# Batched decoder layer with self-attention, cross-attention and a quantised feed-forward

A Trainium2 kernel in raw Bass, and a series of changes to it. Each change is traced through the code, then its result is given.

The kernel runs sixteen batches through a software pipeline: body i prepares batch i+1, does self-attention for batch i, cross-attention for batch i-1, and the second layer norm, feed-forward and output of batch i-2. Each engine runs its own copy of the body, in 32 steps on the Tensor, Scalar and Vector engines, with bodies 2 to 14 in a hardware loop and the others unrolled. The Tensor engine fills two score banks, two transpose banks, two output banks and two projection banks, and `UNITS` fixes the step and the alternating bank of each projection. Scalar does exponentials and copies, Vector does maxima, residual sums and norms, Pool does residual biases, bf16 splits and inverse deviations, and the sync queue moves the data of each batch. Counting semaphores, whose thresholds are computed from the batch or head number, order every shared buffer, including the single `ln_t` and the single `y_out`.

## The inputs

The reference program's inputs, by name, type and shape:

~~~text
x: float32 [16, 256, 256]
ctx_1024: float32 [16, 256, 256]
L0_attn_W_attn: float32 [256, 768]
L0_attn_b_attn: float32 [768]
L0_attn_W_proj: float32 [256, 256]
L0_attn_b_proj: float32 [256]
L0_xattn_Wq: float32 [256, 1024]
L0_xattn_bq: float32 [1024]
L0_xattn_Wk: float32 [256, 1024]
L0_xattn_bk: float32 [1024]
L0_xattn_Wv: float32 [256, 1024]
L0_xattn_bv: float32 [1024]
L0_xattn_Wo: float32 [1024, 256]
L0_xattn_bo: float32 [256]
L0_ffn_weight_q: int8 [256, 256]
L0_ffn_weight_scale: float32 [256]
L0_ffn_bias: float32 [256]
~~~

## The kernel

This version passes the check below.

~~~python
from contextlib import ExitStack
import numpy as np
import concourse.bass as bass
from concourse import mybir
NB, T, C = 16, 256, 256
P = 128
QT = T // P
KC = C // P
H = 16
D1 = C // H
D2 = 64
N2 = H * D2
SC = P + T
STEPS = 2 * H
SLOTS = 6
EPS = 1e-5
QEPS = 1e-6
ROUND = 12582912.0
BIG = 3.0e38
ROPE_BASE = 10000.0
Q_PARTS = (0, 0, 0, 1, 1, 2)
K_PARTS = (0, 1, 2, 0, 1, 0)
PRODUCTS = ((0, 0), (0, 1), (1, 0))
UNITS = [
    (0, "q0", -1), (1, "q1", -1), (2, "q2", -1), (3, "q3", -1), (4, "k0", -1), (5, "o2", -2),
    (6, "k1", -1), (7, "k2", -1), (8, "k3", -1), (9, "v0", -1), (10, "v1", -1), (11, "v2", -1),
    (12, "v3", -1), (13, "xT", 1), (14, "qq", 1), (15, "kk", 1), (17, "xqT", -2), (19, "vv", 1),
    (20, "ffn", -2), (23, "o1", 0), (25, "ctxT", 0), (28, "x1T", 0),
]
LOOP_FROM, LOOP_TO = 2, NB - 1
OUT_USES = 2 + H // 2
def there(b):
    return not isinstance(b, int) or 0 <= b < NB
def head_of(i, t):
    if t < 0:
        i, t = i - 1, t + STEPS
    b = i if t < H else i - 1
    if not there(b):
        return None
    if isinstance(i, int) and i == 0:
        count = t
    elif isinstance(i, int) and i == NB:
        count = STEPS * NB - 2 * H + t
    else:
        count = STEPS * i + (t - H)
    return (1, b, t, count) if t < H else (2, b, t - H, count)
def out_use(i, t):
    if t < 0:
        i, t = i - 1, t + STEPS
    if t < H:
        use = t // 8 if isinstance(i, int) and i == 0 else OUT_USES * i + (t // 8 - 8)
        return use, t % 8 == 0, t % 8 == 7
    p = (t - H) // 2
    use = OUT_USES * NB - 8 + p if isinstance(i, int) and i == NB else OUT_USES * i + (p - 6)
    return use, t % 2 == 0, t % 2 == 1
def out_parity(t):
    t %= STEPS
    return (t // 8 if t < H else (t - H) // 2) % 2
def uses_before(i, n):
    before = sum(there(j + o) for j in range(-1, i) for m, (_, _, o) in enumerate(UNITS) if m % 2 == n % 2)
    return before + sum(there(i + UNITS[m][2]) for m in range(n % 2, n, 2))
def bank_use(i, what, back=0):
    n = [u[1] for u in UNITS].index(what)
    if isinstance(i, int):
        return n % 2, uses_before(i - back, n)
    per_body = len(UNITS) // 2
    first = uses_before(LOOP_FROM - back, n)
    assert uses_before(LOOP_FROM + 1 - back, n) - first == per_body
    return n % 2, per_body * i + (first - per_body * LOOP_FROM)
def units_at(i, t):
    return [what for step, what, off in UNITS if step == t and there(i + off)]
def wait(engine, sem, value):
    if isinstance(value, int) and value <= 0:
        return
    engine.wait_ge(sem, value)
def build(nc, x, ctx_in, w_attn, bqk, bqk_swapped, bv1, w_proj, b_proj, wq, bq, wk, bk, wv, bv, wo, bo,
          wf, wf_scale, bf, ident_in, rel_in, mask_in, rope_in, rope_col_in, out):
    f32, f32r, bf16, i8 = mybir.dt.float32, mybir.dt.float32r, mybir.dt.bfloat16, mybir.dt.int8
    ACT = mybir.ActivationFunctionType
    ALU = mybir.AluOpType
    AX = mybir.AxisListType
    start = 2 ** (-2 ** (-(np.log2(H) - 3)))
    slopes = [float(np.float32(start * start ** h)) for h in range(H)]
    with ExitStack() as stack:
        def sb(name, shape, dt=f32):
            return stack.enter_context(nc.sbuf_tensor(name, shape, dt))
        def bank(name):
            return stack.enter_context(nc.psum_tensor(name, [P, 512], f32))
        def sem(name):
            return stack.enter_context(nc.semaphore(name))
        w1_hl = [sb(f"w1_{n}", [P, KC, 3 * C], f32r) for n in "hl"]
        wq_hl = [sb(f"wq_{n}", [P, KC, N2], f32r) for n in "hl"]
        wk_hl = [sb(f"wk_{n}", [P, KC, N2], f32r) for n in "hl"]
        wv_hl = [sb(f"wv_{n}", [P, KC, N2], f32r) for n in "hl"]
        rope_col = sb("rope_col", [P, 2, 4])
        bqk_c = sb("bqk_c", [P, 2, 4])
        bqk_t = sb("bqk_t", [P, 2, 4])
        bqk_r = sb("bqk_r", [P, 4])
        bv1_b = sb("bv1_b", [P, C])
        wp = sb("wp", [P, KC, C])
        bp_b = sb("bp_b", [P, C])
        bq_c = sb("bq_c", [P, N2 // P])
        bk_c = sb("bk_c", [P, N2 // P])
        bv_b = sb("bv_b", [P, N2])
        wo_s = sb("wo_s", [P, N2 // P, C])
        bo_b = sb("bo_b", [P, C])
        wf_w = sb("wf_w", [P, KC, C // 4], mybir.dt.int32)
        wfT = sb("wfT", [P, KC, C], bf16)
        ws_b = sb("ws_b", [P, C])
        bf_b = sb("bf_b", [P, C])
        ident = sb("ident", [P, P])
        ident_b = sb("ident_b", [P, P], bf16)
        mask1 = sb("mask1", [P, T])
        alibi = sb("alibi", [P, H, T])
        minus_half = sb("minus_half", [P, QT])
        x_in = sb("x_in", [P, QT, C])
        c_in = sb("c_in", [P, QT, C])
        xT_hl = [sb(f"xT_{n}", [P, KC, T], f32r) for n in "hl"]
        qk1 = sb("qk1", [P, 4, T])
        parts = sb("parts", [P, 3, 4, T], bf16)
        q_st = sb("q_st", [SLOTS * D1, H, T], bf16)
        k_st = sb("k_st", [SLOTS * D1, H, T], bf16)
        v1 = sb("v1", [P, QT, H // 2, 64])
        resid1 = sb("resid1", [P, QT, C])
        y1T = sb("y1T", [P, KC, T])
        x1 = sb("x1", [P, QT, C])
        x1T_hl = [sb(f"x1T_{n}", [P, KC, T], f32r) for n in "hl"]
        cT_hl = [sb(f"cT_{n}", [P, KC, T], f32r) for n in "hl"]
        q2 = sb("q2", [P, H // 2, T])
        k2 = sb("k2", [P, H // 2, T])
        v2 = sb("v2", [P, QT, N2])
        y2T = sb("y2T", [P, H // 2, T])
        w1 = alibi[:, 0:6].rearrange("p (k n) t -> p k (n t)", k=KC)
        w1r = alibi[:, 6:10].rearrange("p (k n) t -> p k (n t)", k=KC)
        rope = alibi[:, 10:14].rearrange("p (k n) t -> p k (n t)", k=KC)
        rope_t = y2T[:, 0:4].rearrange("p (k n) t -> p k (n t)", k=KC)
        rel, mask2 = y2T[:, 4], y2T[:, 5]
        wq_raw, wk_raw = (a[:].rearrange("p (k n) t -> p k (n t)", k=KC) for a in (q2, k2))
        wv_raw = v2
        resid2 = sb("resid2", [P, QT, C])
        x2 = sb("x2", [P, QT, C])
        resid3 = x2
        xq = sb("xq", [P, QT, C], bf16)
        xqT = sb("xqT", [P, KC, T], bf16)
        y_out = sb("y_out", [P, QT, C])
        x_div = y_out
        amax = sb("amax", [P, QT])
        x_inv = sb("x_inv", [P, QT])
        x_scale = sb("x_scale", [P, QT])
        ln_t = sb("ln_t", [P, QT, C])
        ln_s = [sb(f"ln_s{n}", [P, QT, 6]) for n in range(3)]
        ln_mv = [sb(f"ln_mv{n}", [P, QT, 2]) for n in range(3)]
        ln_v = [sb(f"ln_v{n}", [P, QT]) for n in range(3)]
        ln_r = [sb(f"ln_r{n}", [P, QT]) for n in range(3)]
        masked = sb("masked", [P, 2, SC])
        neg_max = sb("neg_max", [P, 2, 2])
        probs = sb("probs", [P, 2, SC])
        probsT = sb("probsT", [P, 4, SC])
        sums = sb("sums", [P, 2, H, QT])
        recip_h = sb("recip_h", [P, 2, QT, 8])
        recip = sb("recip", [P, 2, QT, P])
        recipT = recip[:].rearrange("p o q d -> p o (q d)")
        wf_b = probs[:, 0, 0:KC * C // 2].bitcast(bf16).rearrange("p (k c) -> p k c", k=KC)
        parts_dram = nc.dram_tensor("parts_dram", (3, 4, P, T), bf16, kind="Internal").ap()
        score_bank = [bank(f"score_bank{n}") for n in range(2)]
        probsT_bank = [bank(f"probsT_bank{n}") for n in range(2)]
        out_bank = [bank(f"out_bank{n}") for n in range(2)]
        proj_bank = [bank(f"proj_bank{n}") for n in range(2)]
        loaded_first = sem("loaded_first")
        loaded_rest = sem("loaded_rest")
        setup_pool = sem("setup_pool")
        setup_dve = sem("setup_dve")
        wf_turned = sem("wf_turned")
        setup_act = sem("setup_act")
        waited = sem("waited")
        x_loaded = sem("x_loaded")
        c_loaded = sem("c_loaded")
        parts_ready = sem("parts_ready")
        parts_stored = sem("parts_stored")
        stacks_loaded = sem("stacks_loaded")
        resid1_ready = sem("resid1_ready")
        resid2_ready = sem("resid2_ready")
        resid3_ready = sem("resid3_ready")
        scale_steps = sem("scale_steps")
        high_ready = sem("high_ready")
        xT_high = sem("xT_high")
        xq_steps = sem("xq_steps")
        acc_ready = sem("acc_ready")
        ln_steps = [sem(f"ln_steps{n}") for n in range(3)]
        ln_dev = [sem(f"ln_dev{n}") for n in range(3)]
        out_stored = sem("out_stored")
        scores_ready = sem("scores_ready")
        max_ready = sem("max_ready")
        probs_ready = sem("probs_ready")
        turned = sem("turned")
        turned_copied = sem("turned_copied")
        pv_done = sem("pv_done")
        recip_h_ready = sem("recip_h_ready")
        recip_ready = sem("recip_ready")
        out_full = sem("out_full")
        recipT_ready = sem("recipT_ready")
        out_taken = sem("out_taken")
        proj_full = [sem(f"proj_full{n}") for n in range(2)]
        proj_taken = [sem(f"proj_taken{n}") for n in range(2)]
        FIRST_LOADS, REST_LOADS = 10, 13
        FIRST_SETUP = 5
        SETUP = FIRST_SETUP + 2 + H + 3
        LN_VECTOR = 5
        block = stack.enter_context(nc.Block())
        def bodies(engine, body, after_first=lambda: None):
            body(-1)
            after_first()
            for i in range(LOOP_FROM):
                body(i)
            with engine.Fori(LOOP_FROM, LOOP_TO) as i:
                body(i)
            for i in range(LOOP_TO, NB + 2):
                body(i)
        def wait_alone(engine, sem, value):
            engine.wait_ge(sem, value)
            if not isinstance(value, int):
                engine.sem_inc(waited, 1)
        def wait_taken(engine, i, what, back=0):
            n, before = bank_use(i, what, back)
            wait_alone(engine, proj_taken[n], before + 1)
        def tiles(ap):
            return ap.rearrange("(t p) c -> p t c", p=P)
        @block.sync
        def _(sp):
            for dst, src in (
                (ident[:], ident_in), (w1, tiles(w_attn)), (rope, rope_in.partition_broadcast(P)),
                (rope_col[:], rope_col_in), (bqk_c[:, 0], bqk), (bqk_c[:, 1], bqk_swapped),
                (bv1_b[:], bv1.partition_broadcast(P)), (bp_b[:], b_proj.partition_broadcast(P)),
                (mask1[:], mask_in[0]), (wp[:], tiles(w_proj)),
            ):
                sp.dma_start(dst, src).then_inc(loaded_first, 16)
            def body(i):
                if there(i + 1):
                    if there(i):
                        wait_taken(sp, i, "xT", back=1)
                        sp.wait_ge(resid1_ready, i + 1)
                    sp.dma_start(x_in[:], tiles(x[i + 1])).then_inc(x_loaded, 16)
                if there(i):
                    if there(i - 1):
                        wait_taken(sp, i, "ctxT", back=1)
                    sp.dma_start(c_in[:], tiles(ctx_in[i])).then_inc(c_loaded, 16)
                if there(i + 1):
                    wait_alone(sp, parts_ready, 4 * (i + 1) + 4)
                    if there(i):
                        wait_alone(sp, stacks_loaded, 16 * 2 * SLOTS * (i + 1))
                    sp.dma_start(parts_dram.rearrange("l c p t -> p (l c) t"),
                                 parts[:].rearrange("p l c t -> p (l c) t")).then_inc(parts_stored, 16)
                    wait_alone(sp, parts_stored, 16 * (i + 1) + 16)
                    if there(i):
                        sp.wait_ge(scores_ready, head_of(i, H - 1)[3] + 1)
                    for s in range(SLOTS):
                        for st, part, c in ((q_st, Q_PARTS[s], 0), (k_st, K_PARTS[s], KC)):
                            sp.dma_start(
                                st[s * D1:(s + 1) * D1],
                                parts_dram[part, c:c + KC].rearrange("c (h d) t -> d (c h) t", d=D1),
                            ).then_inc(stacks_loaded, 16)
                if there(i - 2):
                    sp.wait_ge(ln_steps[2], LN_VECTOR * (i - 2) + LN_VECTOR)
                    sp.dma_start(tiles(out[i - 2]), y_out[:]).then_inc(out_stored, 16)
            bodies(sp, body)
            sp.wait_ge(out_stored, 16 * NB + 16)
            sp.wait_ge(parts_stored, 16 * NB)
        @block.gpsimd
        def _(pool):
            pool.sem_inc(out_stored, 16)
            nc.gpsimd.memset(minus_half[:], -0.5)
            nc.gpsimd.memset(v1[:], 0.0).then_inc(setup_pool, 1)
            pool.wait_ge(setup_pool, 1)
            pool.wait_ge(loaded_first, 16 * FIRST_LOADS)
            def deviation(n, b):
                wait_alone(pool, ln_steps[n], LN_VECTOR * b + 3)
                nc.gpsimd.tensor_scalar(ln_v[n][:], ln_mv[n][:, :, 1], EPS, None, ALU.add).then_inc(ln_dev[n], 1)
                pool.wait_ge(ln_dev[n], 2 * b + 1)
                nc.gpsimd.tensor_tensor(ln_r[n][:], ln_v[n][:], minus_half[:], ALU.pow).then_inc(ln_dev[n], 1)
            def body(i):
                if there(i - 2):
                    b = i - 2
                    deviation(1, b)
                    pool.wait_ge(xq_steps, 4 * b + 2)
                    nc.gpsimd.tensor_tensor(resid3[:], x2[:], bf_b[:].unsqueeze(1).to_broadcast([P, QT, C]),
                                            ALU.add).then_inc(resid3_ready, 1)
                if there(i - 1):
                    b = i - 1
                    pool.wait_ge(ln_steps[0], LN_VECTOR * b + 5)
                    wait(pool, ln_steps[1], LN_VECTOR * (b - 1) + 1 if there(b - 1) else 0)
                    nc.gpsimd.tensor_tensor(resid2[:], x1[:], bo_b[:].unsqueeze(1).to_broadcast([P, QT, C]),
                                            ALU.add).then_inc(resid2_ready, 1)
                if there(i + 1):
                    b = i + 1
                    wait_taken(pool, i, "kk")
                    if there(i):
                        wait_alone(pool, parts_stored, 16 * b)
                    nc.gpsimd.tensor_copy(parts[:, 0], qk1[:]).then_inc(parts_ready, 1)
                    pool.wait_ge(parts_ready, 4 * b + 1)
                    nc.gpsimd.tensor_tensor(qk1[:], qk1[:], parts[:, 0], ALU.subtract).then_inc(parts_ready, 1)
                    wait_alone(pool, parts_ready, 4 * b + 2)
                    nc.gpsimd.tensor_copy(parts[:, 1], qk1[:]).then_inc(parts_ready, 1)
                    pool.wait_ge(parts_ready, 4 * b + 3)
                    nc.gpsimd.tensor_tensor(parts[:, 2], qk1[:], parts[:, 1], ALU.subtract).then_inc(parts_ready, 1)
                if there(i - 2):
                    deviation(2, i - 2)
                if there(i):
                    deviation(0, i)
                if there(i + 1):
                    b = i + 1
                    if there(i):
                        pool.wait_ge(ln_steps[0], LN_VECTOR * i + 1)
                    pool.wait_ge(x_loaded, 16 * b + 16)
                    nc.gpsimd.tensor_tensor(resid1[:], x_in[:], bp_b[:].unsqueeze(1).to_broadcast([P, QT, C]),
                                            ALU.add).then_inc(resid1_ready, 1)
            bodies(pool, body, lambda: pool.wait_ge(loaded_rest, 16 * REST_LOADS))
        @block.scalar
        def _(act):
            for dst, src in (
                (wf_w[:], tiles(wf)), (wq_raw, tiles(wq)), (wk_raw, tiles(wk)), (wv_raw[:], tiles(wv)),
                (bq_c[:], bq), (bk_c[:], bk), (bv_b[:], bv.partition_broadcast(P)),
                (wo_s[:], tiles(wo)), (bo_b[:], bo.partition_broadcast(P)),
                (ws_b[:], wf_scale.partition_broadcast(P)), (bf_b[:], bf.partition_broadcast(P)),
                (rel, rel_in), (mask2, mask_in[1]),
            ):
                act.dma_start(dst, src).then_inc(loaded_rest, 16)
            act.wait_ge(loaded_first, 16 * FIRST_LOADS)
            nc.scalar.copy(w1_hl[0][:, :, 2 * C:], w1[:, :, 2 * C:]).then_inc(setup_act, 1)
            act.wait_ge(setup_dve, 3)
            nc.scalar.copy(w1_hl[0][:, :, 0:2 * C], w1r).then_inc(setup_act, 1)
            def rest_of_setup():
                act.wait_ge(loaded_rest, 16 * REST_LOADS)
                for (high, _), raw in ((wk_hl, wk_raw), (wv_hl, wv_raw[:]), (wq_hl, wq_raw)):
                    nc.scalar.copy(high[:], raw).then_inc(setup_act, 1)
                act.wait_ge(wf_turned, 1)
                nc.scalar.copy(wfT[:], score_bank[0][:].bitcast(bf16)[:, 0:KC * C].rearrange("p (k o) -> p k o", k=KC)
                               ).then_inc(setup_act, 1)
            def unit(i, what):
                bank_n, before = bank_use(i, what)
                full, taken = proj_full[bank_n], proj_taken[bank_n]
                pb = proj_bank[bank_n]
                if what in ("qq", "kk"):
                    c0 = 0 if what == "qq" else KC
                    act.wait_ge(full, before + 1)
                    wait(act, parts_ready, 4 * (i + 1))
                    for c in range(KC):
                        done = nc.scalar.activation(qk1[:, c0 + c], pb[:, c * T:(c + 1) * T], ACT.Identity,
                                                    bias=bqk_r[:, c0 + c:c0 + c + 1])
                    done.then_inc(taken, 1)
                elif what in ("ctxT", "x1T"):
                    act.wait_ge(full, before + 1)
                    dst = cT_hl[0] if what == "ctxT" else x1T_hl[0]
                    nc.scalar.copy(dst[:], pb[:].rearrange("p (k t) -> p k t", k=KC)).then_inc(high_ready, 1)
                elif what == "xqT":
                    act.wait_ge(full, before + 1)
                    nc.scalar.copy(xqT[:], pb[:].bitcast(bf16)[:, 0:KC * T].rearrange("p (k t) -> p k t", k=KC)
                                   ).then_inc(taken, 1)
                elif what[0] in "qk":
                    dst, bias = (q2, bq_c) if what[0] == "q" else (k2, bk_c)
                    act.wait_ge(full, before + 1)
                    for n in range(2):
                        p = 2 * int(what[1]) + n
                        done = nc.scalar.activation(dst[:, p], pb[:, n * T:(n + 1) * T], ACT.Identity,
                                                    bias=bias[:, p:p + 1])
                    done.then_inc(taken, 1)
            def body(i):
                for t in range(STEPS):
                    if head := head_of(i, t):
                        kind, _, h, n = head
                        act.wait_ge(max_ready, n + 1)
                        wait(act, turned, n - 1)
                        for q, (lo, hi) in enumerate(((0, P), (P, SC))):
                            done = nc.scalar.activation(probs[:, t % 2, lo:hi], masked[:, t % 2, lo:hi], ACT.Exp,
                                                        bias=neg_max[:, t % 2, q:q + 1], scale=-1.0,
                                                        accum_out=sums[:, kind - 1, h, q:q + 1])
                        done.then_inc(probs_ready, 1)
                    if head := head_of(i, t - 2):
                        use, _, last = out_use(i, t - 2)
                        if last:
                            heads, o = 8 if head[0] == 1 else 2, out_parity(t - 2)
                            act.wait_ge(recip_h_ready, use + 1)
                            wait(act, out_taken, use - 1)
                            nc.scalar.copy(
                                recip[:, o].rearrange("p q (h d) -> p q h d", h=heads),
                                recip_h[:, o, :, 0:heads].unsqueeze(3).to_broadcast([P, QT, heads, P // heads]),
                            ).then_inc(recip_ready, 1)
                    if head_of(i, t - 4):
                        use, _, last = out_use(i, t - 4)
                        if last:
                            act.wait_ge(out_full, use + 1)
                            o = out_parity(t - 4)
                            nc.scalar.copy(recipT[:, o], out_bank[o][:, T:2 * T]).then_inc(recipT_ready, 1)
                    for what in units_at(i, t):
                        unit(i, what)
            bodies(act, body, rest_of_setup)
        @block.vector
        def _(dve):
            dve.wait_ge(setup_pool, 1)
            dve.wait_ge(loaded_first, 16 * FIRST_LOADS)
            for k in range(KC):
                pair = w1[:, k, 0:2 * C].rearrange("p (c two) -> p c two", two=2)
                sin = rope[:, 1].rearrange("p (c two) -> p c two", two=2)
                dst = rope_t[:, k].rearrange("p (c two) -> p c two", two=2)
                for e in range(2):
                    nc.vector.tensor_tensor(dst[:, :, e], pair[:, :, 1 - e], sin[:, :, e], ALU.mult)
                nc.vector.tensor_tensor(w1r[:, k], w1[:, k, 0:2 * C], rope[:, 0], ALU.mult)
            nc.vector.tensor_tensor(bqk_t[:], bqk_c[:], rope_col[:], ALU.mult).then_inc(setup_dve, 1)
            dve.wait_ge(setup_dve, 1)
            nc.vector.tensor_tensor(w1r, w1r, rope_t, ALU.add).then_inc(setup_dve, 1)
            nc.vector.tensor_tensor(bqk_r[:], bqk_t[:, 0], bqk_t[:, 1], ALU.add).then_inc(setup_dve, 1)
            dve.wait_ge(setup_act, 1)
            nc.vector.tensor_tensor(w1_hl[1][:, :, 2 * C:], w1[:, :, 2 * C:], w1_hl[0][:, :, 2 * C:].bitcast(f32),
                                    ALU.subtract).then_inc(setup_dve, 1)
            dve.wait_ge(setup_act, 2)
            dve.wait_ge(setup_dve, 2)
            nc.vector.tensor_tensor(w1_hl[1][:, :, 0:2 * C], w1r, w1_hl[0][:, :, 0:2 * C].bitcast(f32),
                                    ALU.subtract).then_inc(setup_dve, 1)
            def rest_of_setup():
                dve.wait_ge(loaded_rest, 16 * REST_LOADS)
                nc.vector.tensor_copy(ident_b[:], ident[:]).then_inc(setup_dve, 1)
                nc.vector.tensor_copy(wf_b, wf_w[:].bitcast(i8)).then_inc(setup_dve, 1)
                dve.wait_ge(setup_dve, FIRST_SETUP)
                for h in range(H):
                    nc.vector.scalar_tensor_tensor(alibi[:, h], rel, 8.0 * slopes[h], mask2,
                                                   ALU.mult, ALU.add).then_inc(setup_dve, 1)
                for n, ((high, low), raw) in enumerate(((wk_hl, wk_raw), (wv_hl, wv_raw[:]), (wq_hl, wq_raw))):
                    dve.wait_ge(setup_act, 3 + n)
                    nc.vector.tensor_tensor(low[:], raw, high[:].bitcast(f32), ALU.subtract).then_inc(setup_dve, 1)
                dve.wait_ge(setup_dve, SETUP)
            def norm_statistics(n, b):
                s = ln_steps[n]
                for q in range(QT):
                    done = nc.vector.bn_stats(ln_s[n][:, q], ln_t[:, q])
                done.then_inc(s, 1)
                wait_alone(dve, s, LN_VECTOR * b + 1)
                for q in range(QT):
                    nc.vector.bn_aggr(ln_mv[n][:, q], ln_s[n][:, q]).then_inc(s, 1)
            def norm_apply(n, b, dst):
                dve.wait_ge(ln_dev[n], 2 * b + 2)
                for q in range(QT):
                    nc.vector.tensor_scalar(dst[:, q], ln_t[:, q], ln_mv[n][:, q, 0:1], ln_r[n][:, q:q + 1],
                                            ALU.subtract, ALU.mult).then_inc(ln_steps[n], 1)
            def unit(i, what):
                bank_n, before = bank_use(i, what)
                full, taken = proj_full[bank_n], proj_taken[bank_n]
                pb = proj_bank[bank_n]
                halves = pb[:].rearrange("p (q c) -> p q c", q=QT)
                if what == "xT":
                    dve.wait_ge(full, before + 1)
                    nc.vector.tensor_copy(xT_hl[0][:], halves).then_inc(xT_high, 1)
                    dve.wait_ge(xT_high, i + 2)
                    nc.vector.tensor_tensor(xT_hl[1][:], halves, xT_hl[0][:].bitcast(f32), ALU.subtract
                                            ).then_inc(taken, 1)
                elif what in ("ctxT", "x1T"):
                    high, low = cT_hl if what == "ctxT" else x1T_hl
                    dve.wait_ge(high_ready, 2 * i + (1 if what == "ctxT" else 2))
                    nc.vector.tensor_tensor(low[:], halves, high[:].bitcast(f32), ALU.subtract).then_inc(taken, 1)
                elif what == "vv":
                    dve.wait_ge(full, before + 1)
                    for q in range(QT):
                        dst = v1[:, q].rearrange("p j (a d) -> p j a d", d=D1)[:, :, 0:4:3, :]
                        done = nc.vector.tensor_tensor(
                            dst, halves[:, q].rearrange("p (j e d) -> p j e d", e=2, d=D1),
                            bv1_b[:].rearrange("p (j e d) -> p j e d", e=2, d=D1), ALU.add)
                    done.then_inc(taken, 1)
                elif what[0] == "v":
                    n = int(what[1])
                    lo = 512 * (n % 2)
                    dve.wait_ge(full, before + 1)
                    nc.vector.tensor_tensor(v2[:, n // 2, lo:lo + 512], pb[:], bv_b[:, lo:lo + 512], ALU.add
                                            ).then_inc(taken, 1)
                elif what in ("o1", "o2"):
                    n, b, resid, resid_ready = ((0, i, resid1, resid1_ready) if what == "o1" else
                                                (1, i - 2, resid2, resid2_ready))
                    last, of = (2, i - 2) if what == "o1" else (0, i - 1) if there(i - 1) else (2, i - 3)
                    if there(of):
                        wait_alone(dve, ln_steps[last], LN_VECTOR * of + LN_VECTOR)
                    dve.wait_ge(full, before + 1)
                    dve.wait_ge(resid_ready, b + 1)
                    nc.vector.tensor_tensor(ln_t[:], halves, resid[:], ALU.add).then_inc(taken, 1)
                    dve.wait_ge(taken, before + 1)
                    norm_statistics(n, b)
                elif what == "ffn":
                    b = i - 2
                    wait_alone(dve, ln_steps[1], LN_VECTOR * b + LN_VECTOR)
                    dve.wait_ge(full, before + 1)
                    dve.wait_ge(resid3_ready, b + 1)
                    for q in range(QT):
                        done = nc.vector.scalar_tensor_tensor(ln_t[:, q], halves[:, q], x_scale[:, q:q + 1], ws_b[:],
                                                              ALU.mult, ALU.mult)
                    done.then_inc(taken, 1)
                    dve.wait_ge(taken, before + 1)
                    nc.vector.tensor_tensor(ln_t[:], ln_t[:], resid3[:], ALU.add).then_inc(acc_ready, 1)
                    dve.wait_ge(acc_ready, b + 1)
                    norm_statistics(2, b)
            def row_scales(b):
                s = scale_steps
                dve.wait_ge(ln_steps[1], LN_VECTOR * b + 5)
                nc.vector.tensor_reduce(amax[:], x2[:], AX.X, ALU.max, apply_absolute_value=True).then_inc(s, 1)
                dve.wait_ge(s, 3 * b + 1)
                nc.vector.tensor_scalar(x_scale[:], amax[:], QEPS, 1.0 / 127.0, ALU.max, ALU.mult).then_inc(s, 1)
                dve.wait_ge(s, 3 * b + 2)
                nc.vector.reciprocal(x_inv[:], x_scale[:]).then_inc(s, 1)
            def quantise(b):
                dve.wait_ge(scale_steps, 3 * b + 3)
                dve.wait_ge(out_stored, 16 * b + 16)
                for q in range(QT):
                    nc.vector.tensor_scalar(x_div[:, q], x2[:, q], x_inv[:, q:q + 1], ROUND, ALU.mult, ALU.add
                                            ).then_inc(xq_steps, 1)
                dve.wait_ge(xq_steps, 4 * b + 2)
                nc.vector.tensor_scalar(x_div[:], x_div[:], ROUND, -128.0, ALU.subtract, ALU.max).then_inc(xq_steps, 1)
                dve.wait_ge(xq_steps, 4 * b + 3)
                nc.vector.tensor_scalar(xq[:], x_div[:], 127.0, None, ALU.min).then_inc(xq_steps, 1)
            def body(i):
                for t in range(STEPS):
                    if head := head_of(i, t):
                        kind, _, h, n = head
                        wait(dve, probs_ready, n - 1)
                        wait_alone(dve, scores_ready, n + 1)
                        for q, (lo, hi) in enumerate(((0, P), (P, SC))):
                            done = nc.vector.tensor_tensor_reduce(
                                out=masked[:, t % 2, lo:hi], in0=score_bank[t % 2][:, lo:hi],
                                in1=(mask1 if kind == 1 else alibi[:, h])[:, T - (hi - lo):T],
                                scale=-0.25 if kind == 1 else -0.125, scalar=BIG, op0=ALU.add, op1=ALU.min,
                                accum_out=neg_max[:, t % 2, q:q + 1])
                        done.then_inc(max_ready, 1)
                    if head := head_of(i, t - 2):
                        kind, _, h, n = head
                        dve.wait_ge(turned, n + 1)
                        if t % 2 == 0:
                            wait(dve, pv_done, n - 2)
                        nc.vector.tensor_copy(probsT[:, (t - 2) % 4], probsT_bank[t % 2][:, 0:SC]).then_inc(turned_copied, 1)
                        if out_use(i, t - 2)[2]:
                            heads = 8 if kind == 1 else 2
                            of = sums[:, kind - 1, h + 1 - heads:h + 1]
                            dst = recip_h[:, out_parity(t - 2), :, 0:heads]
                            if kind == 1:
                                nc.vector.reciprocal(dst.rearrange("p q (j e) -> p q j e", e=2),
                                                     of.rearrange("p (e j) q -> p q j e", e=2)
                                                     ).then_inc(recip_h_ready, 1)
                            else:
                                nc.vector.reciprocal(dst, of.rearrange("p h q -> p q h")).then_inc(recip_h_ready, 1)
                    if head := head_of(i, t - 5):
                        kind, _, h, n = head
                        use, _, last = out_use(i, t - 5)
                        if last:
                            dve.wait_ge(recipT_ready, use + 1)
                            o = out_parity(t - 5)
                            dst = y1T[:, h // 8] if kind == 1 else y2T[:, h // 2]
                            nc.vector.tensor_tensor(dst, out_bank[o][:, 0:T], recipT[:, o], ALU.mult
                                                    ).then_inc(out_taken, 1)
                    for what in units_at(i, t):
                        unit(i, what)
                    if t == 7 and there(i - 2):
                        norm_apply(1, i - 2, x2)
                    if t == 8 and there(i - 2):
                        row_scales(i - 2)
                    if t == 13 and there(i - 2):
                        quantise(i - 2)
                    if t == 22 and there(i - 2):
                        norm_apply(2, i - 2, y_out)
                    if t == 25 and there(i):
                        if there(i - 1):
                            dve.wait_ge(resid2_ready, i)
                        norm_apply(0, i, x1)
            bodies(dve, body, rest_of_setup)
        @block.tensor
        def _(pe):
            pe.wait_ge(loaded_first, 16 * FIRST_LOADS)
            pe.wait_ge(setup_dve, FIRST_SETUP)
            pe.wait_ge(setup_pool, 1)
            def rest_of_setup():
                pe.wait_ge(setup_dve, SETUP)
                turned_w = score_bank[0][:].bitcast(bf16)
                for k in range(KC):
                    for o in range(KC):
                        done = nc.tensor.transpose(turned_w[:, k * C + o * P:k * C + (o + 1) * P],
                                                   wf_b[:, o, k * P:(k + 1) * P], ident_b[:])
                done.then_inc(wf_turned, 1)
                pe.wait_ge(setup_act, 6)
            def turn(pb, src):
                for k in range(KC):
                    for q in range(QT):
                        done = nc.tensor.transpose(pb[:, k * T + q * P:k * T + (q + 1) * P],
                                                   src[:, q, k * P:(k + 1) * P], ident[:])
                return done
            def by_channel(pb, n, w_hl, col, src_hl):
                steps = [(k, w, s) for k in range(KC) for w, s in PRODUCTS]
                for m, (k, w, s) in enumerate(steps):
                    done = nc.tensor.matmul(pb[:, n * T:(n + 1) * T], w_hl[w][:, k, col:col + P], src_hl[s][:, k],
                                            start=(m == 0), stop=(m == len(steps) - 1))
                return done
            def by_token(out_ap, src_hl, q, w_hl, lo, hi):
                steps = [(k, w, s) for k in range(KC) for w, s in PRODUCTS]
                for m, (k, w, s) in enumerate(steps):
                    done = nc.tensor.matmul(out_ap, src_hl[s][:, k, q * P:(q + 1) * P], w_hl[w][:, k, lo:hi],
                                            start=(m == 0), stop=(m == len(steps) - 1))
                return done
            def by_token_whole(out_ap, srcT, q, w, chunks):
                for k in range(chunks):
                    done = nc.tensor.matmul(out_ap, srcT[:, k, q * P:(q + 1) * P], w[:, k],
                                            start=(k == 0), stop=(k == chunks - 1))
                return done
            def unit(i, what):
                bank_n, before = bank_use(i, what)
                pb = proj_bank[bank_n]
                wait(pe, proj_taken[bank_n], before)
                def operand(of, back=0):
                    if bank_use(i, of, back)[0] != bank_n:
                        wait_taken(pe, i, of, back)
                if what == "xT":
                    pe.wait_ge(x_loaded, 16 * (i + 1) + 16)
                    done = turn(pb, x_in)
                elif what in ("qq", "kk"):
                    operand("xT")
                    for c in range(KC):
                        done = by_channel(pb, c, w1_hl, (0 if what == "qq" else C) + c * P, xT_hl)
                elif what == "vv":
                    for q in range(QT):
                        done = by_token(pb[:, q * C:(q + 1) * C], xT_hl, q, w1_hl, 2 * C, 3 * C)
                elif what == "o1":
                    pe.wait_ge(out_taken, out_use(i, H - 1)[0] + 1)
                    for q in range(QT):
                        done = by_token_whole(pb[:, q * C:(q + 1) * C], y1T, q, wp, KC)
                elif what == "ctxT":
                    pe.wait_ge(c_loaded, 16 * i + 16)
                    done = turn(pb, c_in)
                elif what == "x1T":
                    pe.wait_ge(ln_steps[0], LN_VECTOR * i + 5)
                    done = turn(pb, x1)
                elif what[0] in "qk":
                    if what == "q0":
                        operand("x1T", back=1)
                    if what == "k0":
                        operand("ctxT", back=1)
                    for n in range(2):
                        p = 2 * int(what[1]) + n
                        w_hl, src_hl = (wq_hl, x1T_hl) if what[0] == "q" else (wk_hl, cT_hl)
                        done = by_channel(pb, n, w_hl, p * P, src_hl)
                elif what[0] == "v":
                    n = int(what[1])
                    lo = 512 * (n % 2)
                    done = by_token(pb[:], cT_hl, n // 2, wv_hl, lo, lo + 512)
                elif what == "o2":
                    pe.wait_ge(out_taken, out_use(i, -1)[0] + 1)
                    for q in range(QT):
                        done = by_token_whole(pb[:, q * C:(q + 1) * C], y2T, q, wo_s, N2 // P)
                elif what == "xqT":
                    pe.wait_ge(xq_steps, 4 * (i - 2) + 4)
                    pbh = pb[:].bitcast(bf16)
                    for k in range(KC):
                        for q in range(QT):
                            done = nc.tensor.transpose(pbh[:, k * T + q * P:k * T + (q + 1) * P],
                                                       xq[:, q, k * P:(k + 1) * P], ident_b[:])
                elif what == "ffn":
                    operand("xqT")
                    for q in range(QT):
                        done = by_token_whole(pb[:, q * C:(q + 1) * C], xqT, q, wfT, KC)
                done.then_inc(proj_full[bank_n], 1)
            def scores(i, t):
                kind, b, h, n = head_of(i, t)
                sbk = score_bank[t % 2]
                wait(pe, max_ready, n - 1)
                if h == 0 and kind == 1:
                    pe.wait_ge(stacks_loaded, 16 * 2 * SLOTS * b + 16 * 2 * SLOTS)
                if h == 0 and kind == 2:
                    wait_taken(pe, i, "k3")
                for q, (lo, hi) in enumerate(((0, P), (P, SC))):
                    if kind == 1:
                        lhsT, rhs = q_st[:, h, q * P:(q + 1) * P], k_st[:, h, 0:hi - lo]
                    else:
                        r = D2 * (h % 2)
                        lhsT, rhs = q2[r:r + D2, h // 2, q * P:(q + 1) * P], k2[r:r + D2, h // 2, 0:hi - lo]
                    done = nc.tensor.matmul(sbk[:, lo:hi], lhsT, rhs, start=True, stop=True)
                done.then_inc(scores_ready, 1)
            def turn_probs(n, s):
                pe.wait_ge(probs_ready, n + 1)
                wait(pe, turned_copied, n - 1)
                for c in range(3):
                    done = nc.tensor.transpose(probsT_bank[s][:, c * P:(c + 1) * P],
                                               probs[:, s, c * P:(c + 1) * P], ident[:])
                done.then_inc(turned, 1)
            def times_v(i, t):
                kind, b, h, n = head_of(i, t)
                use, first, _ = out_use(i, t)
                ob = out_bank[out_parity(t)]
                pe.wait_ge(turned_copied, n + 2)
                if first:
                    wait(pe, out_taken, use - 1)
                if h == 0:
                    if kind == 1:
                        wait_taken(pe, i, "vv", back=1)
                    else:
                        wait_taken(pe, i, "v3")
                for kt, (lo, plo, phi) in enumerate(((0, 0, T), (P, T, SC))):
                    for g in (h, h + 1):
                        if kind == 1:
                            j, e = g % 4, g % 8 // 4
                            r, m, opens, closes = 32 * j, 32, e == 0, e == 1
                            v = v1[:, kt, g // 8 * 4 + j, 32 * e:32 * e + 32]
                        else:
                            r, m, opens, closes = D2 * (g % 2), D2, True, True
                            v = v2[:, kt, g * D2:(g + 1) * D2]
                        done = nc.tensor.matmul(ob[r:r + m, lo:T], v, probsT[:, (t + g - h) % 4, plo:phi],
                                                start=opens and kt == 0, stop=closes and kt == 1,
                                                skip_group_check=True)
                done.then_inc(pv_done, 2)
            def turn_recip(i, t):
                use, _, last = out_use(i, t)
                if last:
                    pe.wait_ge(recip_ready, use + 1)
                    ob = out_bank[out_parity(t)]
                    for q in range(QT):
                        done = nc.tensor.transpose(ob[:, T + q * P:T + (q + 1) * P], recip[:, out_parity(t), q],
                                                   ident[:])
                    done.then_inc(out_full, 1)
            def body(i):
                for t in range(STEPS):
                    if head_of(i, t):
                        scores(i, t)
                    if head := head_of(i, t - 2):
                        turn_probs(head[3], t % 2)
                    if head_of(i, t - 4):
                        turn_recip(i, t - 4)
                    if t % 2 == 0 and head_of(i, t - 4):
                        times_v(i, t - 4)
                    for what in units_at(i, t):
                        unit(i, what)
            bodies(pe, body, rest_of_setup)
_OUT = ((NB, T, C), "float32")
def constants():
    rows = np.arange(P, dtype=np.float32)[:, None]
    rel = ((rows + P) - np.arange(T, dtype=np.float32)[None, :]).astype(np.float32)
    mask = np.stack([np.where(rel >= 0, 0, -1e30), np.where(rel >= 0, 0, -8e9)]).astype(np.float32)
    theta = (1.0 / np.float32(ROPE_BASE) ** (np.arange(0, D1, 2, dtype=np.float32) / np.float32(D1))).astype(np.float32)
    ang = (np.arange(H, dtype=np.float32)[:, None] * theta[None, :]).astype(np.float32)
    cos = np.repeat(np.cos(ang), 2, 1).reshape(C)
    sin = np.stack([-np.sin(ang), np.sin(ang)], -1).reshape(C)
    rope = np.stack([np.tile(cos, 2), np.tile(sin, 2)]).astype(np.float32)
    rope_col = np.stack([np.tile(v.reshape(KC, P).T, (1, 2)) for v in (cos, sin)], 1).astype(np.float32)
    return {"ident": np.eye(P, dtype=np.float32), "rel": rel, "mask": mask,
            "rope": rope, "rope_col": np.ascontiguousarray(rope_col)}
def kernel(**inputs):
    import concourse.bacc as bacc
    from concourse.bass_utils import run_bass_kernel_spmd as run
    a = {k: np.asarray(v) for k, v in inputs.items()}
    b_attn = a["L0_attn_b_attn"]
    def shared_rows(v, axis):
        shape = v.shape[:axis] + (H // 8, 2, 4, D1) + v.shape[axis + 1:]
        return np.swapaxes(v.reshape(shape), axis + 1, axis + 2).reshape(v.shape)
    w_attn = a["L0_attn_W_attn"]
    const = constants()
    arrays = {
        "x": a["x"], "ctx": a["ctx_1024"], "w_attn": np.concatenate([w_attn[:, :2 * C], shared_rows(w_attn[:, 2 * C:], 1)], 1),
        "bqk": b_attn[:2 * C].reshape(4, P).T,
        "bqk_swapped": b_attn[:2 * C].reshape(C, 2)[:, ::-1].reshape(4, P).T,
        "bv1": shared_rows(b_attn[2 * C:], 0), "w_proj": shared_rows(a["L0_attn_W_proj"], 0), "b_proj": a["L0_attn_b_proj"],
        "wq": a["L0_xattn_Wq"], "bq": a["L0_xattn_bq"].reshape(-1, P).T,
        "wk": a["L0_xattn_Wk"], "bk": a["L0_xattn_bk"].reshape(-1, P).T,
        "wv": a["L0_xattn_Wv"], "bv": a["L0_xattn_bv"], "wo": a["L0_xattn_Wo"], "bo": a["L0_xattn_bo"],
        "wf": np.ascontiguousarray(a["L0_ffn_weight_q"]).view(np.int32), "wf_scale": a["L0_ffn_weight_scale"], "bf": a["L0_ffn_bias"],
        "ident": const["ident"], "rel": const["rel"], "mask": const["mask"],
        "rope": const["rope"], "rope_col": const["rope_col"],
    }
    nc = bacc.Bacc("TRN2", target_bir_lowering=False, num_devices=1)
    args = []
    for name in arrays:
        arrays[name] = np.ascontiguousarray(arrays[name])
        args.append(nc.dram_tensor(f"in_{name}", arrays[name].shape, mybir.dt.from_np(arrays[name].dtype),
                                   kind="ExternalInput").ap())
    args.append(nc.dram_tensor("out", _OUT[0], mybir.dt.float32, kind="ExternalOutput").ap())
    build(nc, *args)
    r = run(nc, [{f"in_{name}": v for name, v in arrays.items()}], core_ids=[0])
    return r.results[0]["out"]
~~~

## The check

Each version is built for the chip and then run in the instruction-level simulator with its race detector on. The run must end, and the outputs must be finite and agree with the reference within bounds. A version can fail by a data race (a PSUM bank conflict among them), a semaphore race, a deadlock, NaN or inf, wrong values, a read of memory that it has not written, or a refusal by the build. The simulator fills memory that was never written with NaN and refuses most reads of bytes that still belong to an earlier tile.

## Change 1, to the kernel above

~~~diff
--- before.py
+++ after.py
@@ -482,7 +482,6 @@
                     norm_statistics(n, b)
                 elif what == "ffn":
                     b = i - 2
-                    wait_alone(dve, ln_steps[1], LN_VECTOR * b + LN_VECTOR)
                     dve.wait_ge(full, before + 1)
                     dve.wait_ge(resid3_ready, b + 1)
                     for q in range(QT):
~~~

The change removes the Vector engine's wait on `ln_steps[1]` at the head of the `ffn` unit. Two things are to be checked: whether an earlier Vector wait, such as the one in `row_scales`, already puts both `norm_apply(1, ...)` reads of `ln_t` before the `ffn` writes, and whether the waits on `full` and `resid3_ready` suffice for the other operands of the first `scalar_tensor_tensor`.

For one batch `norm_statistics(1, b)` adds 1 to `ln_steps[1]` for `bn_stats` and 2 for `bn_aggr`, and `norm_apply(1, b, x2)` adds 2, one per `q`. The total is `LN_VECTOR`, 5. The two `norm_apply` instructions at step 7 are the reads of `ln_t` at stake. At step 8 the Vector queue runs `row_scales(b)` with the same `b = i - 2`, and it opens with `dve.wait_ge(ln_steps[1], LN_VECTOR * b + 5)`. That is the removed threshold. Nothing on the Vector queue passes step 8 until both reads have completed, and `ffn` comes at step 20. No `ln_t` access lies between, since `o1` is at step 23.

The first `scalar_tensor_tensor` reads `halves`, `x_scale` and `ws_b`. `full` covers the matmuls behind `halves`. `x_scale` raises `scale_steps` to 3b+2, and `row_scales` waits for that before its reciprocal. `ws_b` arrived before `loaded_rest` reached 16 × 13 in setup. In this unit `resid3` is read only by the following add, behind `resid3_ready`. Every operand and the overwritten buffer stay ordered.

Verdict: it passes the check.

Result: the version passed the check.

## Change 2, to the kernel above

~~~diff
--- before.py
+++ after.py
@@ -23,9 +23,9 @@
 PRODUCTS = ((0, 0), (0, 1), (1, 0))
 UNITS = [
     (0, "q0", -1), (1, "q1", -1), (2, "q2", -1), (3, "q3", -1), (4, "k0", -1), (5, "o2", -2),
-    (6, "k1", -1), (7, "k2", -1), (8, "k3", -1), (9, "v0", -1), (10, "v1", -1), (11, "v2", -1),
-    (12, "v3", -1), (13, "xT", 1), (14, "qq", 1), (15, "kk", 1), (17, "xqT", -2), (19, "vv", 1),
-    (20, "ffn", -2), (23, "o1", 0), (25, "ctxT", 0), (28, "x1T", 0),
+    (6, "k1", -1), (7, "k2", -1), (8, "k3", -1), (9, "v0", -1), (10, "xqT", -2), (11, "v1", -1),
+    (12, "v2", -1), (13, "ffn", -2), (14, "v3", -1), (15, "xT", 1), (16, "qq", 1), (17, "kk", 1),
+    (19, "vv", 1), (21, "o1", 0), (23, "ctxT", 0), (25, "x1T", 0),
 ]
 LOOP_FROM, LOOP_TO = 2, NB - 1
 OUT_USES = 2 + H // 2
@@ -244,6 +244,9 @@
                     if there(i - 1):
                         wait_taken(sp, i, "ctxT", back=1)
                     sp.dma_start(c_in[:], tiles(ctx_in[i])).then_inc(c_loaded, 16)
+                if there(i - 2):
+                    sp.wait_ge(ln_steps[2], LN_VECTOR * (i - 2) + LN_VECTOR)
+                    sp.dma_start(tiles(out[i - 2]), y_out[:]).then_inc(out_stored, 16)
                 if there(i + 1):
                     wait_alone(sp, parts_ready, 4 * (i + 1) + 4)
                     if there(i):
@@ -259,9 +262,6 @@
                                 st[s * D1:(s + 1) * D1],
                                 parts_dram[part, c:c + KC].rearrange("c (h d) t -> d (c h) t", d=D1),
                             ).then_inc(stacks_loaded, 16)
-                if there(i - 2):
-                    sp.wait_ge(ln_steps[2], LN_VECTOR * (i - 2) + LN_VECTOR)
-                    sp.dma_start(tiles(out[i - 2]), y_out[:]).then_inc(out_stored, 16)
             bodies(sp, body)
             sp.wait_ge(out_stored, 16 * NB + 16)
             sp.wait_ge(parts_stored, 16 * NB)
@@ -284,6 +284,7 @@
                     pool.wait_ge(xq_steps, 4 * b + 2)
                     nc.gpsimd.tensor_tensor(resid3[:], x2[:], bf_b[:].unsqueeze(1).to_broadcast([P, QT, C]),
                                             ALU.add).then_inc(resid3_ready, 1)
+                    deviation(2, b)
                 if there(i - 1):
                     b = i - 1
                     pool.wait_ge(ln_steps[0], LN_VECTOR * b + 5)
@@ -302,8 +303,6 @@
                     nc.gpsimd.tensor_copy(parts[:, 1], qk1[:]).then_inc(parts_ready, 1)
                     pool.wait_ge(parts_ready, 4 * b + 3)
                     nc.gpsimd.tensor_tensor(parts[:, 2], qk1[:], parts[:, 1], ALU.subtract).then_inc(parts_ready, 1)
-                if there(i - 2):
-                    deviation(2, i - 2)
                 if there(i):
                     deviation(0, i)
                 if there(i + 1):
@@ -472,9 +471,6 @@
                 elif what in ("o1", "o2"):
                     n, b, resid, resid_ready = ((0, i, resid1, resid1_ready) if what == "o1" else
                                                 (1, i - 2, resid2, resid2_ready))
-                    last, of = (2, i - 2) if what == "o1" else (0, i - 1) if there(i - 1) else (2, i - 3)
-                    if there(of):
-                        wait_alone(dve, ln_steps[last], LN_VECTOR * of + LN_VECTOR)
                     dve.wait_ge(full, before + 1)
                     dve.wait_ge(resid_ready, b + 1)
                     nc.vector.tensor_tensor(ln_t[:], halves, resid[:], ALU.add).then_inc(taken, 1)
@@ -540,26 +536,25 @@
                                                      ).then_inc(recip_h_ready, 1)
                             else:
                                 nc.vector.reciprocal(dst, of.rearrange("p h q -> p q h")).then_inc(recip_h_ready, 1)
-                    if head := head_of(i, t - 5):
+                    if head := head_of(i, t - 4):
                         kind, _, h, n = head
-                        use, _, last = out_use(i, t - 5)
+                        use, _, last = out_use(i, t - 4)
                         if last:
                             dve.wait_ge(recipT_ready, use + 1)
-                            o = out_parity(t - 5)
+                            o = out_parity(t - 4)
                             dst = y1T[:, h // 8] if kind == 1 else y2T[:, h // 2]
                             nc.vector.tensor_tensor(dst, out_bank[o][:, 0:T], recipT[:, o], ALU.mult
                                                     ).then_inc(out_taken, 1)
                     for what in units_at(i, t):
                         unit(i, what)
-                    if t == 7 and there(i - 2):
+                    if t == 6 and there(i - 2):
                         norm_apply(1, i - 2, x2)
+                        row_scales(i - 2)
                     if t == 8 and there(i - 2):
-                        row_scales(i - 2)
-                    if t == 13 and there(i - 2):
                         quantise(i - 2)
-                    if t == 22 and there(i - 2):
+                    if t == 15 and there(i - 2):
                         norm_apply(2, i - 2, y_out)
-                    if t == 25 and there(i):
+                    if t == 22 and there(i):
                         if there(i - 1):
                             dve.wait_ge(resid2_ready, i)
                         norm_apply(0, i, x1)
~~~

The change reorders `UNITS`, moves the feed-forward steps, the output store and `deviation(2, b)` earlier, and drops the `ln_steps` wait from `o1` and `o2`. Two things are to be checked: whether the writes of `ln_t` in `o1` and `o2` stay ordered after the preceding `norm_apply` reads, and whether the new positions of `deviation(2, b)` and the `y_out` store leave no cycle of waits among engines.

Before `o2` at step 5, the last reader of `ln_t` is `norm_apply(0, i - 1)` at step 22 of the previous body. The Tensor engine's `x1T` at step 25 waits for its 5(i-1)+5, Scalar copies that result and raises `high_ready`, and Vector's `x1T` waits for it. Before `o1` at step 21, the last reader is `norm_apply(2, i - 2)` at step 15. Vector's head at step 16 raises `max_ready`, step 18's scores wait for it through `wait(pe, max_ready, n - 1)`, and Vector waits for those scores. The Trainium skill's page "PSUM — Partial Sum Buffer" gives VectorE a strict FIFO and increments on completion, so those reads are over. Body 16's heads order `norm_apply(2, 14)` before body 17's `o2` by this path.

Pool's `deviation(2, b)` waits for `ffn` at step 13. Up to there Vector needs `resid2`, stacks and the `y_out` store from body i-1, plus `deviation(1, b)` and `resid3`, which precede it. This body's `resid2` serves step 22. The `y_out` store waits for step 15, after the `x_in` and `c_in` loads are issued; the stacks behind it serve body i+1. No wait points backwards.

Verdict: it passes the check.

Result: the version passed the check.

## Change 3, on top of change 2

~~~diff
--- before.py
+++ after.py
@@ -478,7 +478,6 @@
                     norm_statistics(n, b)
                 elif what == "ffn":
                     b = i - 2
-                    wait_alone(dve, ln_steps[1], LN_VECTOR * b + LN_VECTOR)
                     dve.wait_ge(full, before + 1)
                     dve.wait_ge(resid3_ready, b + 1)
                     for q in range(QT):
~~~

The change removes the `ffn` unit's wait on `ln_steps[1]`, the last explicit wait of that kind placed directly before a unit overwrites `ln_t`. Two things are to be checked: whether the `ln_steps[1]` wait in `row_scales`, now run at step 6, orders the `norm_apply(1, ...)` reads of `ln_t` before the `ffn` writes, and whether `x_scale` is complete when `scalar_tensor_tensor` reads it.

At step 6 the Vector queue runs `norm_apply(1, i - 2, x2)` and then `row_scales(i - 2)`. The two `norm_apply` instructions read `ln_t` and raise `ln_steps[1]` from 5b+3 to 5b+5, because `norm_statistics` has already added 1 + 2. `row_scales` begins with `dve.wait_ge(ln_steps[1], LN_VECTOR * b + 5)`, the same semaphore, value and batch as the deleted line. The queue cannot reach `quantise` at step 8 or `ffn` at step 13 before both reads have completed. Between steps 6 and 13 the Vector queue runs the heads' work, `quantise`, `v0`, `v1` and `v2`, none of which touches `ln_t`.

`x_scale` is written by the second instruction of `row_scales`, which raises `scale_steps` to 3b+2. The reciprocal waits for 3b+2, and `quantise` waits for 3b+3, both on this queue ahead of `ffn`. The next `row_scales` belongs to body i+1, so `x_scale` holds batch b's value. `halves` is covered by `full`, and `resid3` by `resid3_ready` before the add that reads it. The order of `ln_t` and the operands is intact.

Verdict: it passes the check.

Result: the version passed the check.
